# A change to a kernel

A Trainium2 kernel in Tile for eight cores. Each change is traced through the code before it is run; then its result is given, and at the end why.

## The inputs

From the reference program:

~~~python
kernel_name = 'mk_conv_attn_hybrid_d2_conv_nhwc512_r2_d53e91'
~~~

The reference program's inputs, by name, type and shape, before any split over the cores:

~~~text
x: bfloat16 [4, 32, 32, 256]
L0_conv_W_theta: bfloat16 [256, 32]
L0_conv_b_theta: bfloat16 [32]
L0_conv_W_phi: bfloat16 [256, 32]
L0_conv_b_phi: bfloat16 [32]
L0_conv_W_g: bfloat16 [256, 32]
L0_conv_b_g: bfloat16 [32]
L0_conv_W_out: bfloat16 [32, 256]
L0_conv_b_out: bfloat16 [256]
L1_attn_w_qkv: bfloat16 [768, 256]
L1_attn_w_out: bfloat16 [256, 256]
L1_attn_b_out: bfloat16 [256]
L1_ffn_W_gate: bfloat16 [256, 16]
L1_ffn_W1: bfloat16 [16, 256, 512]
L1_ffn_W2: bfloat16 [16, 512, 256]
~~~

## The kernel

This version passes the check below.

~~~python
import numpy as np
from concourse import bass, mybir
from concourse.libnrt import PhysicalAddress, get_dma_mask_from_physical, logical_to_physical_core_id
F16 = mybir.dt.float16
F32 = mybir.dt.float32
BF = mybir.dt.bfloat16
I32 = mybir.dt.int32
U32 = mybir.dt.uint32
AF = mybir.ActivationFunctionType
OP = mybir.AluOpType
AX = mybir.AxisListType
ET = mybir.EngineType
TB = 128
NOVF = 7
SCR = 1152
NCOL = SCR + TB
def input_shard_spec():
    return {"x": (("core_a", "core_b"), None, None, None)}
def _consts():
    c16 = np.zeros((128, 432), np.float16)
    c16[:, 0:128] = np.eye(128)
    c16[:, 128:256] = np.triu(np.ones((128, 128)), 1)
    for p in range(128):
        c16[p, 256 + p // 8] = 0.125
    c16[:, 272:288] = np.arange(16)
    c16[:, 288:296] = np.arange(128)[:, None] + 128 * np.arange(8)[None, :]
    c16[:, 304:432] = 2 * np.eye(128)
    return c16
def _peer(arm, r):
    dst = logical_to_physical_core_id(arm.logical - arm.logical % 8 + r, arm.node_id_4)
    pa = PhysicalAddress.from_phys(dst)
    return {"pid": pa.pnc, "routing_id": pa.rid, "dma_engine_mask": get_dma_mask_from_physical(arm.pa.phys, dst)}
def kernel(tc, ins, outs):
    nc = tc.nc
    T, A, V, G = nc.tensor, nc.scalar, nc.vector, nc.gpsimd
    import ml_dtypes
    c16_d = nc.inline_tensor(_consts(), name="c16_d")
    idb_d = nc.inline_tensor(np.eye(128).astype(ml_dtypes.bfloat16), name="idb_d")
    iota_d = nc.inline_tensor(np.tile(2 * np.arange(1024), (128, 1)).astype(np.float16), name="iota_d")
    o7_d = nc.inline_tensor(np.repeat(np.arange(NOVF), 16)[None, :].astype(np.float32), name="o7_d")
    pid = nc.partition_id([ET.SP])
    hb = pid % 2
    ob = 1 - hb
    with (
        tc.sbuf_pool(name="sb", bufs=1) as sb,
        tc.sbuf_pool(name="wk", bufs=2) as wk,
        tc.psum_pool(name="pu", bufs=2) as pu,
        tc.psum_pool(name="pg", bufs=4) as pg,
    ):
        def unit():
            return pu.tile([128, 2, 512], F32, name="u")
        def gbank(dt=F32):
            return pg.tile([128, 512 if dt == F32 else 1024], dt, name="g", tag="g")
        ones = sb.tile([128, 128], F16, name="ones")
        V.memset(ones[:], 1.0)
        sx = sb.tile([128, 1152], F16, name="sx")
        rx = sb.tile([128, 1152], F16, name="rx")
        Z = sb.tile([128, 4, 32], F16, name="Z")
        Zp = sb.tile([128, 4, 32], F16, name="Zp")
        every = sb.tile([128, 7, 1024], BF, name="every")
        A.preload_act_table_set("natural_log_exp_and_others")
        x_d = ins["x"][0].rearrange("h w c -> (h w) c")
        x = sb.tile([128, 8, 256], BF, name="x", tag="xx")
        idb = sb.tile([128, 128], BF, name="idb")
        nc.gpsimd.dma_start(out=idb[:], in_=idb_d[:, :])
        for i, r0 in enumerate((hb * 512, ob * 512)):
            nc.sync.dma_start(out=x[:, 4 * i:4 * i + 4], in_=x_d[bass.ds(r0, 512)].rearrange("(j p) c -> p j c", p=128))
        wtp = sb.tile([128, 3, 2, 32], BF, name="wtp")
        bcol = sb.tile([128, 2], BF, name="bcol")
        bg = sb.tile([32, 1], BF, name="bg")
        for i, n in enumerate(("theta", "phi", "g")):
            nc.scalar.dma_start(out=wtp[:, i], in_=ins[f"L0_conv_W_{n}"].rearrange("(k p) f -> p k f", p=128))
        for i, n in enumerate(("theta", "phi")):
            nc.scalar.dma_start(out=bcol[:, i:i + 1], in_=ins[f"L0_conv_b_{n}"][None, :, None].to_broadcast([4, 32, 1]))
        c16 = sb.tile([128, 432], F16, name="c16")
        nc.sync.dma_start(out=c16[:], in_=c16_d[:, :])
        idh, tri, avg, io16, sid, id2 = c16[:, 0:128], c16[:, 128:256], c16[:, 256:272], c16[:, 272:288], c16[:, 288:296], c16[:, 304:432]
        wo0 = sb.tile([33, 256], BF, name="wo0")
        nc.sync.dma_start(out=bg[:], in_=ins["L0_conv_b_g"][:, None])
        nc.sync.dma_start(out=wo0[0:32], in_=ins["L0_conv_W_out"][:, :])
        nc.sync.dma_start(out=wo0[32:33], in_=ins["L0_conv_b_out"][None, :])
        wr = sb.tile([128, 5, 256], BF, name="wr")
        for i, r0 in enumerate((hb * 128, ob * 128, 256 + hb * 128, 256 + ob * 128, 512 + hb * 128)):
            nc.sync.dma_start(out=wr[:, i], in_=ins["L1_attn_w_qkv"][bass.ds(r0, 128)])
        wor = sb.tile([128, 2, 2, 128], BF, name="wor")
        for i, r0 in enumerate((hb * 128, ob * 128)):
            nc.sync.dma_start(out=wor[:, :, i], in_=ins["L1_attn_w_out"][:, bass.ds(r0, 128)].rearrange("(k p) c -> p k c", p=128))
        bo1 = sb.tile([1, 256], BF, name="bo1")
        nc.sync.dma_start(out=bo1[:], in_=ins["L1_attn_b_out"][None, :])
        wg = sb.tile([128, 2, 16], BF, name="wg")
        nc.sync.dma_start(out=wg[:], in_=ins["L1_ffn_W_gate"].rearrange("(k p) e -> p k e", p=128))
        iota = sb.tile([128, 1024], F16, name="iota")
        o7 = sb.tile([1, NOVF, 16], F32, name="o7")
        nc.sync.dma_start(out=iota[:], in_=iota_d[:, :])
        nc.sync.dma_start(out=o7[:], in_=o7_d.rearrange("a (i e) -> a i e", e=16))
        W1 = sb.tile([128, 16, 2, 512], BF, name="W1")
        W2 = sb.tile([128, 16, 4, 256], BF, name="W2")
        def load_experts(lo, hi):
            for e in range(lo, hi, 4):
                nc.sync.dma_start(out=W1[:, e:e + 4], in_=ins["L1_ffn_W1"][e:e + 4].rearrange("e (k p) h -> p e k h", p=128))
                nc.sync.dma_start(out=W2[:, e:e + 4], in_=ins["L1_ffn_W2"][e:e + 4].rearrange("e (k p) h -> p e k h", p=128))
        load_experts(0, 8)
        onesb = sb.tile([1, 128], BF, name="onesb")
        G.memset(onesb[:], 1.0)
        epsc = sb.tile([128, 1], F32, name="epsc")
        V.memset(epsc[:], 1e-5)
        V.memset(every[:, 0:4], 0.0)
        G.memset(every[:, 4:7], 0.0)
        with tc.collective(replica_groups=[list(range(8))], shared_outs=[rx[:], Zp[:], every[:]], sems=9) as cc:
            _body(**locals())
def _body(tc, nc, T, A, V, G, cc, outs, sb, wk, unit, gbank, sx, rx, Z, Zp, every, x, idb, wtp, bcol, bg, idh, tri, avg, io16, sid, id2,
          wo0, wr, wor, bo1, wg, iota, o7, W1, W2, ones, onesb, epsc, load_experts, **_):
    s_x, s_z, *s_o = cc.sems
    def warm(n, lhsT=None):
        p = gbank()
        lhsT = ones[:] if lhsT is None else lhsT
        for i in range(n):
            m = T.matmul(p[0:lhsT.shape[-1]], lhsT=lhsT, rhs=ones[:, None, :].to_broadcast([128, 4, 128]), start=True, stop=True)
            tc.keep_in_program_order(m)
    warm(7)
    xT = sb.tile([128, 2, 1024], BF, name="xT", tag="x4")
    for half in range(2):
        p = gbank(BF)
        for k in range(2):
            for j in range(4):
                T.transpose(p[:, (4 * k + j) * 128:(4 * k + j + 1) * 128], x[:, half * 4 + j, k * 128:(k + 1) * 128], idb[:])
        V.tensor_copy(xT[:, 0, half * 512:(half + 1) * 512], p[:, 0:512])
        A.copy(xT[:, 1, half * 512:(half + 1) * 512], p[:, 512:1024])
    wrep = sb.tile([128, 2, 2, 4, 32], BF, name="wrep")
    for i in range(2):
        V.tensor_copy(wrep[:, i], wtp[:, i, :, None, :].to_broadcast([128, 2, 4, 32]))
    bf32 = sb.tile([128, 2], F32, name="bf32")
    V.tensor_copy(bf32[:], bcol[:, 0:2])
    th = sb.tile([128, 512], F16, name="th")
    ph = sb.tile([128, 1024], F16, name="ph")
    for i, half in ((0, 0), (1, 0), (1, 1)):
        p = gbank()
        for k in range(2):
            T.matmul(p[:], lhsT=wrep[:, i, k].rearrange("p r f -> p (r f)"), rhs=xT[:, k, half * 512:half * 512 + 512], start=k == 0, stop=k == 1)
        dst = (th if i == 0 else ph)[:, half * 512:half * 512 + 512]
        if half == 0 and i == 1:
            V.tensor_scalar(dst, p[:], bf32[:, i:i + 1], None, OP.add)
        else:
            A.activation(dst, p[:], AF.Identity, bias=bf32[:, i:i + 1])
    ga = sb.tile([128, 8, 33], F16, name="ga")
    G.memset(ga[:, :, 32:33], 1.0)
    bgl = sb.tile([32, 33], BF, name="bgl")
    wa = sb.tile([33, 257], F16, name="wa")
    def values(_):
        p = gbank()
        for c in range(8):
            for k in range(2):
                T.matmul(p[:, c * 32:c * 32 + 32], lhsT=xT[:, k, c * 128:c * 128 + 128], rhs=wtp[:, 2, k], start=k == 0, stop=k == 1)
        A.copy(ga[:, :, 0:32], p[:, 0:256].rearrange("p (c f) -> p c f", f=32))
        G.memset(bgl[:], 0.0)
        G.tensor_copy(bgl[:, 32:33], bg[:])
        G.memset(wa[0:32, 256:257], 0.0)
        G.memset(wa[32:33, 256:257], 1.0)
        G.tensor_copy(wa[0:32, 0:256], wo0[0:32])
        p = gbank()
        T.matmul(p[0:33, 0:256], lhsT=bgl[:], rhs=wo0[0:32], start=True, stop=True)
        V.tensor_tensor(wa[32:33, 0:256], p[32:33, 0:256], wo0[32:33], OP.add)
    t = sb.tile([128, 4, 256], F32, name="t")
    mv = sb.tile([128, 4, 2], F32, name="mv")
    rstd = sb.tile([128, 4], F32, name="rstd")
    xn = sb.tile([128, 4, 256], F16, name="xn", tag="n2")
    xnT = sx[:, 0:1024].rearrange("p (k n) -> p k n", k=2)
    xlT = sx[:, 1024:1152].rearrange("p (k n) -> p k n", k=2)
    def ln_stats(src, mv, rstd, c):
        st = wk.tile([128, 6], F32, name="st", bufs=4)
        V.bn_stats(st[:], src[:, c])
        V.bn_aggr(mv[:, c], st[:])
        lv = wk.tile([128, 1], F32, name="lv", bufs=4)
        A.activation(lv[:], mv[:, c, 1:2], AF.Ln, bias=epsc[:])
        A.activation(rstd[:, c:c + 1], lv[:], AF.Exp, scale=-0.5)
    def run(order, **stages):
        for w in order.split():
            stages[w[:-1]](int(w[-1]))
    es, ts = {}, {}
    def l0_scores(c):
        u = unit()
        for j in range(2):
            r = 32 * ((2 * c + j) % 4)
            T.matmul(u[:, j], lhsT=th[r:r + 32, c * 128:c * 128 + 128], rhs=ph[r:r + 32, j * 512:j * 512 + 512], start=True, stop=True)
        nm = wk.tile([128, 1], F32, name="nm", bufs=4)
        V.reduce_max(nm[:], u[:], AX.XY, negate=True)
        es[c] = e = wk.tile([128, 8, 128], F16, name="e0", bufs=3)
        A.activation(e[:].rearrange("p m n -> p (m n)"), u[:].rearrange("p j n -> p (j n)"), AF.Exp, bias=nm[:])
    def turn(c):
        p = gbank(F16)
        for m in range(8):
            T.transpose(p[:, m * 128:m * 128 + 128], es[c][:, m], idh)
        ts[c] = eT = wk.tile([128, 8, 128], F16, name="eT", bufs=3)
        return p, eT
    def l0_turn(c):
        p, eT = turn(c)
        if c % 2:
            V.tensor_copy(eT[:].rearrange("p m n -> p (m n)"), p[:])
        else:
            A.copy(eT[:].rearrange("p m n -> p (m n)"), p[:])
    def l0_pv(c):
        es[c] = p = gbank() if c < 2 else unit()[:, 0]
        for m in range(8):
            T.matmul(p[0:33, 0:128], lhsT=ga[:, m], rhs=ts[c][:, m], start=m == 0, stop=m == 7)
        ts[c] = oT = wk.tile([33, 128], F16, name="oT", bufs=3)
        V.tensor_copy(oT[:], p[0:33, 0:128])
    def l0_out(c):
        p, oT = es[c], ts[c]
        T.matmul(p[:, 128:385], lhsT=oT[:], rhs=wa[:], start=True, stop=True)
        rc = wk.tile([128, 1], F32, name="rc")
        V.reciprocal(rc[:], p[:, 384:385])
        V.scalar_tensor_tensor(t[:, c], p[:, 128:384], rc[:], x[:, c], OP.mult, OP.add)
        ln_stats(t, mv, rstd, c)
    def l0_norm(c):
        V.tensor_scalar(xn[:, c], t[:, c], mv[:, c, 0:1], rstd[:, c:c + 1], OP.subtract, OP.mult)
        p = gbank()
        pT = p[:, 0:128].bitcast(F16)
        for k in range(2):
            T.transpose(pT[:, k * 128:k * 128 + 128], xn[:, c, k * 128:k * 128 + 128], idh)
        for k in range(2):
            T.matmul(p[:, 128 + k * 16:144 + k * 16], lhsT=xn[:, c, k * 128:k * 128 + 128], rhs=avg, start=True, stop=True)
        A.copy(xnT[:, :, c * 128:c * 128 + 128], pT.rearrange("p (k n) -> p k n", k=2))
        V.tensor_copy(xlT[:, :, c * 16:c * 16 + 16], p[:, 128:160].rearrange("p (k n) -> p k n", k=2))
    wT = sb.tile([128, 5, 2, 128], BF, name="wT")
    woT = sb.tile([128, 2, 2, 128], BF, name="woT")
    def weights(j):
        p = gbank(BF)
        if j < 2:
            i0, n = ((0, 4), (4, 1))[j]
            for i in range(n):
                for k in range(2):
                    T.transpose(p[:, (i * 2 + k) * 128:(i * 2 + k + 1) * 128], wr[:, i0 + i, k * 128:(k + 1) * 128], idb[:])
            A.copy(wT[:, i0:i0 + n].rearrange("p i k c -> p (i k c)"), p[:, 0:n * 256])
        else:
            for g in range(2):
                for k in range(2):
                    T.transpose(p[:, (g * 2 + k) * 128:(g * 2 + k + 1) * 128], wor[:, k, g], idb[:])
            A.copy(woT[:].rearrange("p i k c -> p (i k c)"), p[:, 0:512])
    run("s0 s1 v0 w0 w1 h6 s2 t0 h1 s3 t1 h1 p0 t2 h1 o0 p1 h1 t3 n0 h1 o1 p2 h2 n1 o2 p3 h2 n2 o3 h5 n3",
        v=values, h=warm, s=l0_scores, t=l0_turn, p=l0_pv, o=l0_out, n=l0_norm, w=weights)
    for arm in tc.SwitchCoreId([ET.Pool], n=128):
        cc.remote_dma(rx[:], sx[:], remote_sem=s_x, **_peer(arm, arm.logical % 8 ^ 1))
    cc.wait_inc(s_x, 16, acquire=[rx[:]])
    after = sb.tile([1, 16], F16, name="after")
    nc.sync.dma_start(out=after[:], in_=rx[0:1, 0:16])
    load_experts(8, 16)
    pxnT = rx[:, 0:1024].rearrange("p (k n) -> p k n", k=2)
    pxlT = rx[:, 1024:1152].rearrange("p (k n) -> p k n", k=2)
    SC = 32 ** -0.5
    q = sb.tile([128, 2, 512], F16, name="q", tag="q2")
    kT = sb.tile([128, 1024], F16, name="kT", tag="k2")
    va = sb.tile([128, 8, 4, 33], F16, name="va")
    G.memset(va[:, :, :, 32:33], 1.0)
    for g in range(2):
        p = gbank()
        for k in range(2):
            T.matmul(p[:], lhsT=wT[:, g, k], rhs=xnT[:, k], start=k == 0, stop=k == 1)
        A.activation(q[:, g], p[:], AF.Copy, scale=SC)
    ql = sb.tile([128, 128], F16, name="ql")
    kl = sb.tile([128, 2, 128], F16, name="kl")
    def landmarks(half):
        lm = (xlT, pxlT)[half]
        p = gbank()
        for i, w in enumerate((0, 2, 3)):
            for k in range(2):
                T.matmul(p[:, i * 64:i * 64 + 64], lhsT=wT[:, w, k], rhs=lm[:, k], start=k == 0, stop=k == 1)
        hs = slice(half * 64, half * 64 + 64)
        A.activation(ql[:, hs], p[:, 0:64], AF.Copy, scale=SC)
        V.tensor_copy(kl[:, 0, hs], p[:, 64:128])
        V.tensor_copy(kl[:, 1, 64 - half * 64:128 - half * 64], p[:, 128:192])
    def keys(half):
        act = (xnT, pxnT)[half]
        p = gbank()
        for k in range(2):
            T.matmul(p[:], lhsT=wT[:, 2, k], rhs=act[:, k], start=k == 0, stop=k == 1)
        A.copy(kT[:, half * 512:half * 512 + 512], p[:])
    def vals(half):
        act = (xnT, pxnT)[half]
        p = gbank()
        for c4 in range(4):
            for k in range(2):
                T.matmul(p[:, c4 * 128:c4 * 128 + 128], lhsT=act[:, k, c4 * 128:c4 * 128 + 128], rhs=wT[:, 4, k], start=k == 0, stop=k == 1)
        V.tensor_copy(va[:, half * 4:half * 4 + 4, :, 0:32], p[:].rearrange("p (c h f) -> p c h f", c=4, h=4))
    NM1 = sb.tile([128, 2, 4, 4, 32], F16, name="NM1")
    G.memset(NM1[:], 0.0)
    nmh = [sb.tile([128, 2, 4, 4], F16, name=f"nmh{i}") for i in range(2)]
    def k1_max(i):
        half, pr = divmod(i, 2)
        u = unit()
        for j in range(2):
            r = 32 * (2 * pr + j)
            for g in range(2):
                o = 64 * (half ^ g)
                for c in range(4):
                    T.matmul(u[:, j, g * 256 + c * 64:g * 256 + c * 64 + 64], lhsT=q[r:r + 32, g, c * 128:c * 128 + 128], rhs=kl[r:r + 32, g, o:o + 64], start=True, stop=True)
        V.reduce_max(nmh[half][:, :, :, 2 * pr:2 * pr + 2].rearrange("p g c h -> p h g c"), u[:].rearrange("p j (g c m) -> p j g c m", g=2, c=4), AX.X, negate=True)
    landmarks(0)
    k1_max(0)
    keys(0)
    k1_max(1)
    vals(0)
    landmarks(1)
    weights(2)
    A2 = sb.tile([128, 4, 128], F16, name="A2")
    AT2 = sb.tile([128, 4, 128], F16, name="AT2")
    ic = sb.tile([128, 4], F32, name="ic")
    nic = sb.tile([128, 4], F32, name="nic")
    E2 = sb.tile([128, 4, 128], F32, name="E2")
    s2 = sb.tile([128, 4], F32, name="s2")
    k2p = [gbank() for _ in range(4)]
    nm2 = sb.tile([128, 4], F32, name="nm2")
    for h in range(4):
        r = 32 * h
        T.matmul(k2p[h][:, 0:128], lhsT=ql[r:r + 32], rhs=kl[r:r + 32, 0], start=True, stop=True)
    for h in range(4):
        V.reduce_max(nm2[:, h:h + 1], k2p[h][:, 0:128], AX.X, negate=True)
        A.activation(E2[:, h], k2p[h][:, 0:128], AF.Exp, bias=nm2[:, h:h + 1], accum_out=s2[:, h:h + 1])
    keys(1)
    vals(1)
    S = []
    def a2(_):
        r2 = sb.tile([128, 4], F32, name="r2")
        V.reciprocal(r2[:], s2[:])
        V.tensor_tensor(A2[:], E2[:], r2[:, :, None].to_broadcast([128, 4, 128]), OP.mult)
        p = gbank(F16)
        for h in range(4):
            T.transpose(p[:, h * 128:h * 128 + 128], A2[:, h], idh)
        A.copy(AT2[:], p[:, 0:512].rearrange("p (h c) -> p h c", h=4))
        p = gbank()
        T.matmul(p[:], lhsT=ones[:], rhs=A2[:].rearrange("p h c -> p (h c)"), start=True, stop=True)
        n1 = sb.tile([128, 4], F32, name="n1")
        V.reduce_max(n1[:], p[:].rearrange("p (h c) -> p h c", h=4), AX.X)
        V.reciprocal(ic[:], n1[:])
        V.tensor_scalar(nic[:], ic[:], -1.0, None, OP.mult)
    def s_step(i):
        p = gbank()
        a = S[-1] if i else AT2
        if i:
            T.matmul(p[:], lhsT=id2, rhs=a[:].rearrange("p h c -> p (h c)"), start=True, stop=False)
        for h in range(4):
            T.matmul(p[:, h * 128:h * 128 + 128], lhsT=a[:, h], rhs=a[:, h], start=i == 0, stop=h == 3 or i == 0)
        Sn = sb.tile([128, 4, 128], F16, name=f"S{i}", tag=f"S{i % 3}")
        pv = p[:].rearrange("p (h c) -> p h c", h=4)
        if i:
            A.copy(Sn[:], pv)
        else:
            V.tensor_tensor(Sn[:], pv, nic[:, :, None].to_broadcast([128, 4, 128]), OP.mult)
        S.append(Sn)
    Wc = sb.tile([128, 4, 32], F16, name="Wc0")
    def k3_scores(h):
        u = unit()
        r = 32 * h
        for j in range(2):
            T.matmul(u[:, j], lhsT=ql[r:r + 32], rhs=kT[r:r + 32, j * 512:j * 512 + 512], start=True, stop=True)
        nm = wk.tile([128, 1], F32, name="nm", bufs=4)
        V.reduce_max(nm[:], u[:], AX.XY, negate=True)
        es[h] = e = wk.tile([128, 8, 128], F16, name="e0", bufs=3)
        A.activation(e[:].rearrange("p m n -> p (m n)"), u[:].rearrange("p j n -> p (j n)"), AF.Exp, bias=nm[:])
    def k3_turn(h):
        p, eT = turn(h)
        if h % 2:
            V.tensor_copy(eT[:].rearrange("p m n -> p (m n)"), p[:])
        else:
            A.copy(eT[:].rearrange("p m n -> p (m n)"), p[:])
    def k3_v(h):
        p = gbank()
        for c in range(8):
            T.matmul(p[:, 0:33], lhsT=ts[h][:, c], rhs=va[:, c, h], start=c == 0, stop=c == 7)
        r3 = wk.tile([128, 1], F32, name="r3")
        V.reciprocal(r3[:], p[:, 32:33])
        V.tensor_scalar(Wc[:, h], p[:, 0:32], r3[:], None, OP.mult)
    B = [A2]
    def b_step(i):
        p = gbank()
        b = B[-1]
        T.matmul(p[:], lhsT=id2, rhs=b[:].rearrange("p h c -> p (h c)"), start=True, stop=False)
        for h in range(4):
            T.matmul(p[:, h * 128:h * 128 + 128], lhsT=S[i][:, h], rhs=b[:, h], start=False, stop=h == 3)
        Bn = sb.tile([128, 4, 128], F16, name=f"B{i}", tag=f"B{i % 2}")
        pv = p[:].rearrange("p (h c) -> p h c", h=4)
        if i % 2:
            A.copy(Bn[:], pv)
        else:
            V.tensor_copy(Bn[:], pv)
        B.append(Bn)
    def z_out(_):
        p = gbank()
        for h in range(4):
            T.matmul(p[:, h * 32:h * 32 + 32], lhsT=B[6][:, h], rhs=Wc[:, h], start=True, stop=True)
        V.tensor_tensor(Z[:], p[:, 0:128].rearrange("p (h c) -> p h c", h=4), ic[:, :, None].to_broadcast([128, 4, 32]), OP.mult)
    e1 = sb.tile([128, 2, 4, 512], F16, name="e1", tag="p8")
    nmT1 = sb.tile([128, 2, 512], F16, name="nmT1")
    rs = sb.tile([128, 2, 512], F32, name="rs", tag="x4")
    def k1_nm(g):
        V.tensor_tensor(NM1[:, g, :, :, 0], nmh[0][:, g], nmh[1][:, g], OP.min)
        p = gbank(F16)
        for c in range(4):
            T.transpose(p[:, c * 128:c * 128 + 128], NM1[:, g, c].rearrange("p h f -> p (h f)"), idh)
        A.copy(nmT1[:, g], p[:, 0:512])
    def k1_exp(i):
        g, pr = divmod(i, 2)
        u = unit()
        for j in range(2):
            r = 32 * (2 * pr + j)
            T.matmul(u[:, j], lhsT=ones[r:r + 32, :], rhs=nmT1[r:r + 32, g], start=True, stop=False)
            T.matmul(u[:, j], lhsT=kl[r:r + 32, g], rhs=q[r:r + 32, g], start=False, stop=True)
        A.activation(e1[:, g, 2 * pr:2 * pr + 2], u[:], AF.Exp)
    def k1_sum(g):
        p = gbank()
        for h in range(4):
            T.matmul(p[32 * h:32 * h + 32], lhsT=ones[:, 0:32], rhs=e1[:, g, h], start=True, stop=True)
        ls = wk.tile([128, 512], F32, name="ls", bufs=1)
        A.activation(ls[:], p[:], AF.Ln)
        A.activation(rs[:, g], ls[:], AF.Exp, scale=-1.0)
    run("h3 a0 c0 c1 h3 s0 c2 t0 b0 s1 c3 t1 b1 s2 v0 t2 b2 v1 s3 t3 v2 b3 s4 v3 b4 s5 m2 b5 z0 "
        "h1 m3 h1 n0 h1 n1 e0 e1 d0 e2 e3 d1",
        h=warm,
        c=k3_scores, a=a2, s=s_step, t=k3_turn, v=k3_v, b=b_step, z=z_out, m=k1_max, n=k1_nm, e=k1_exp, d=k1_sum)
    for arm in tc.SwitchCoreId([ET.Pool], n=128):
        cc.remote_dma(Zp[:], Z[:], remote_sem=s_z, **_peer(arm, arm.logical % 8 ^ 1))
    cc.wait_inc(s_z, 16, acquire=[Zp[:]])
    aT = sb.tile([128, 2, 512], F16, name="aT")
    def k1_z(g):
        p = gbank()
        for h in range(4):
            T.matmul(p[32 * h:32 * h + 32], lhsT=(Z, Zp)[g][:, h], rhs=e1[:, g, h], start=True, stop=True)
        V.tensor_tensor(aT[:, g], p[:], rs[:, g], OP.mult)
    run("z0 z1", z=k1_z)
    t2 = sb.tile([128, 4, 256], F32, name="t2")
    mv2 = sb.tile([128, 4, 2], F32, name="mv2")
    rstd2 = sb.tile([128, 4], F32, name="rstd2")
    xn2 = sb.tile([128, 4, 256], F16, name="xn2", tag="n2")
    xn2T = sb.tile([128, 2, 512], F16, name="xn2T", tag="k2")
    lg = sb.tile([128, 4, 16], F32, name="lgt")
    m8 = sb.tile([128, 4, 8], F32, name="m8")
    i8 = sb.tile([128, 4, 8], U32, name="i8")
    def l1_out(c):
        p = gbank()
        T.matmul(p[:, 0:256], lhsT=onesb[:], rhs=bo1[:], start=True, stop=False)
        for g in range(2):
            T.matmul(p[:, 0:256], lhsT=aT[:, g, c * 128:c * 128 + 128], rhs=woT[:, g].rearrange("p k c -> p (k c)"), start=False, stop=g == 1)
        V.tensor_tensor(t2[:, c], p[:, 0:256], t[:, c], OP.add)
        ln_stats(t2, mv2, rstd2, c)
    def l1_norm(c):
        V.tensor_scalar(xn2[:, c], t2[:, c], mv2[:, c, 0:1], rstd2[:, c:c + 1], OP.subtract, OP.mult)
        p = gbank()
        pT = p[:, 0:128].bitcast(F16)
        for k in range(2):
            T.transpose(pT[:, k * 128:k * 128 + 128], xn2[:, c, k * 128:k * 128 + 128], idh)
        A.copy(xn2T[:, :, c * 128:c * 128 + 128], pT.rearrange("p (k n) -> p k n", k=2))
        ts[c] = p
    def l1_logits(c):
        p = ts[c]
        for k in range(2):
            T.matmul(p[:, 128:144], lhsT=xn2T[:, k, c * 128:c * 128 + 128], rhs=wg[:, k], start=k == 0, stop=k == 1)
        A.copy(lg[:, c], p[:, 128:144])
        V.max(m8[:, c], lg[:, c])
        V.max_index(i8[:, c], m8[:, c], lg[:, c])
    run("o0 o1 n0 o2 n1 g0 o3 n2 g1 n3 g2 g3", o=l1_out, n=l1_norm, g=l1_logits)
    idxf = sb.tile([128, 4, 2], F16, name="idxf")
    V.tensor_copy(idxf[:], i8[:, :, 0:2])
    oh = sb.tile([128, 2, 4, 16], F16, name="oh")
    for kk in range(2):
        V.tensor_tensor(oh[:, kk], io16[:, None, :].to_broadcast([128, 4, 16]), idxf[:, :, kk:kk + 1].to_broadcast([128, 4, 16]), OP.is_equal)
    M = sb.tile([128, 4, 16], F16, name="M")
    V.tensor_tensor(M[:], oh[:, 0], oh[:, 1], OP.add)
    dl = sb.tile([128, 4, 16], F32, name="dl")
    V.tensor_tensor(dl[:], lg[:], m8[:, :, 0:1].to_broadcast([128, 4, 16]), OP.subtract)
    ex = sb.tile([128, 4, 16], F32, name="ex")
    A.activation(ex[:], dl[:], AF.Exp)
    gl = sb.tile([1, 1], F32, name="gl")
    A.activation(gl[:], ex[0:1, 0, 0:1], AF.Gelu)
    p = gbank()
    for c in range(4):
        T.matmul(p[:, 64:80], lhsT=ones[:], rhs=M[:, c], start=c == 0, stop=c == 3)
    for c in range(4):
        for c2 in range(c):
            T.matmul(p[:, c * 16:c * 16 + 16], lhsT=ones[:], rhs=M[:, c2], start=c2 == 0, stop=False)
        T.matmul(p[:, c * 16:c * 16 + 16], lhsT=tri, rhs=M[:, c], start=c == 0, stop=True)
    cnt = sb.tile([128, 17], F32, name="cnt")
    V.memset(cnt[:, 0:1], 0.0)
    V.tensor_copy(cnt[:, 1:17], p[:, 64:80])
    inc_ = sb.tile([128, 17], F32, name="incl")
    V.tensor_tensor_scan(inc_[:], cnt[:], cnt[:], 0.0, OP.add, OP.bypass)
    off = inc_[:, 0:16]
    base = sb.tile([128, 4, 16], F32, name="base")
    V.tensor_tensor(base[:], p[:, 0:64].rearrange("p (c e) -> p c e", c=4), off[:, None, :].to_broadcast([128, 4, 16]), OP.add)
    tmp = sb.tile([128, 2, 4, 16], F32, name="tmp")
    V.tensor_tensor(tmp[:], base[:, None].to_broadcast([128, 2, 4, 16]), oh[:], OP.mult)
    pos = sb.tile([128, 2, 4], F32, name="pos")
    V.reduce_sum(pos[:], tmp[:], AX.X)
    psn = sb.tile([128, 4], F32, name="psn")
    V.scalar_tensor_tensor(psn[:], pos[:, 0], -1.0, pos[:, 1], OP.mult, OP.subtract)
    pdf = sb.tile([128, 4], F32, name="pdf")
    V.tensor_tensor(pdf[:], pos[:, 0], pos[:, 1], OP.subtract)
    V.scalar_tensor_tensor(pdf[:], pdf[:], -1.0, pdf[:], OP.mult, OP.max)
    V.tensor_scalar(pos[:], pos[:], 2.0, None, OP.mult)
    rint = sb.tile([1, 17 + 2 * NOVF], I32, name="rint")
    V.tensor_copy(rint[:, 0:16], off[0:1])
    P = sb.tile([128, 4, 1024], F16, name="P", tag="p8")
    for c in range(4):
        pa = wk.tile([128, 1024], F16, name="pa", tag="e0", bufs=3)
        if c % 2:
            A.activation(pa[:], iota[:], AF.Abs, bias=psn[:, c:c + 1])
            V.tensor_scalar(P[:, c], pa[:], pdf[:, c:c + 1], None, OP.is_equal)
        else:
            V.tensor_scalar(P[:, c], iota[:], pos[:, 0, c:c + 1], None, OP.is_equal)
            V.tensor_scalar(pa[:], iota[:], pos[:, 1, c:c + 1], None, OP.is_equal)
            V.tensor_tensor(P[:, c], P[:, c], pa[:], OP.add)
    xs = sb.tile([128, 2, NCOL], F16, name="xs")
    ys = sb.tile([128, 2, NCOL], F16, name="ys")
    G.memset(xs[:, :, 1024:NCOL], 0.0)
    us = [unit(), unit()]
    warm(12, M[:, 0])
    for c in range(4):
        for half in range(2):
            for k in range(2):
                T.matmul(us[half][:, k], lhsT=xn2[:, c, k * 128:k * 128 + 128], rhs=P[:, c, half * 512:half * 512 + 512], start=c == 0, stop=c == 3)
    for half in range(2):
        A.copy(xs[:, 0, half * 512:half * 512 + 512], us[half][:, 0])
        V.tensor_copy(xs[:, 1, half * 512:half * 512 + 512], us[half][:, 1])
    sm = sb.tile([128, 4], F32, name="sm")
    V.reduce_sum(sm[:], ex[:], AX.X)
    V.reciprocal(sm[:], sm[:])
    V.tensor_tensor(ex[:], ex[:], M[:], OP.mult)
    Gt = sb.tile([128, 4, 16], F16, name="Gt")
    V.tensor_tensor(Gt[:], ex[:], sm[:, :, None].to_broadcast([128, 4, 16]), OP.mult)
    B8 = [128, 8, 16]
    Es = sb.tile(B8, F32, name="Es")
    El = sb.tile(B8, F32, name="El")
    V.tensor_tensor(Es[:], sid[:, :, None].to_broadcast(B8), off[:, None, :].to_broadcast(B8), OP.is_ge)
    V.tensor_tensor(El[:], sid[:, :, None].to_broadcast(B8), inc_[:, None, 1:17].to_broadcast(B8), OP.is_ge)
    G.tensor_tensor(Es[:], Es[:], El[:], OP.subtract)
    c1 = cnt[0:1, 1:17]
    ov = sb.tile([1, 16], F32, name="ov")
    ov2 = sb.tile([1, 16], F32, name="ov2")
    G.tensor_scalar(ov[:], c1, 128.5, None, OP.is_gt)
    for th_ in (256.5, 384.5):
        G.tensor_scalar(ov2[:], c1, th_, None, OP.is_gt)
        G.tensor_tensor(ov[:], ov[:], ov2[:], OP.add)
    oi = sb.tile([1, 16], F32, name="oi")
    V.tensor_tensor_scan(oi[:], ov[:], ov[:], 0.0, OP.add, OP.bypass)
    ox = sb.tile([1, 16], F32, name="ox")
    G.tensor_tensor(ox[:], oi[:], ov[:], OP.subtract)
    B7 = [1, NOVF, 16]
    ge = sb.tile(B7, F32, name="ge")
    V.tensor_tensor(ge[:], o7[:], ox[:, None, :].to_broadcast(B7), OP.is_ge)
    lt = sb.tile(B7, F32, name="lt")
    V.tensor_tensor(lt[:], o7[:], oi[:, None, :].to_broadcast(B7), OP.is_lt)
    sel = sb.tile(B7, F32, name="sel")
    G.tensor_tensor(sel[:], ge[:], lt[:], OP.mult)
    sA = sb.tile(B7, F32, name="sA")
    G.tensor_tensor(sA[:], o7[:], ox[:, None, :].to_broadcast(B7), OP.subtract)
    G.tensor_scalar(sA[:], sA[:], 128.0, 128.0, OP.mult, OP.add)
    cm = sb.tile([1, 16], F32, name="cm")
    G.tensor_scalar(cm[:], c1, -128.0, None, OP.add)
    V.tensor_tensor(sA[:], sA[:], cm[:, None, :].to_broadcast(B7), OP.min)
    G.tensor_tensor(sA[:], sA[:], off[0:1, None, :].to_broadcast(B7), OP.add)
    G.tensor_tensor(sA[:], sA[:], sel[:], OP.mult)
    se = sb.tile(B7, F32, name="se")
    G.tensor_tensor(se[:], sel[:], io16[0:1, None, :].to_broadcast(B7), OP.mult)
    ri = sb.tile([1, 1 + 2 * NOVF], F32, name="ri")
    V.tensor_copy(ri[:, 0:1], oi[:, 15:16])
    V.reduce_sum(ri[:, 1:1 + NOVF], sA[:], AX.X)
    V.reduce_sum(ri[:, 1 + NOVF:], se[:], AX.X)
    V.tensor_copy(rint[:, 16:], ri[:])
    def vload(ap, **kw):
        return nc.values_load_multi_w_load_instructions(ap, skip_runtime_bounds_check_because="offsets are sums of counts that add to 1024", **kw)[1]
    PT = sb.tile([128, 8, 512], F16, name="PT")
    gs = sb.tile([128, 8], F32, name="gs")
    W1s = [sb.tile([128, 2, 512], BF, name=f"W1s{i}") for i in range(2)]
    W2s = [sb.tile([128, 4, 256], BF, name=f"W2s{i}") for i in range(2)]
    def fetch(i):
        V.tensor_copy(W1s[i % 2][:], W1[:, bass.ds(exq[i], 1)].rearrange("p a k h -> p (a k) h"))
        V.tensor_copy(W2s[i % 2][:], W2[:, bass.ds(exq[i], 1)].rearrange("p a k h -> p (a k) h"))
    hov = [sb.tile([128, 4, TB], F16, name=f"hov{i}") for i in range(2)]
    def ffn1(w, o, h=None):
        u = gbank()
        for hc in range(4):
            for k in range(2):
                T.matmul(u[:, hc * 128:hc * 128 + 128], lhsT=w[:, k, hc * 128:hc * 128 + 128], rhs=xs[:, k, bass.ds(o, TB)], start=k == 0, stop=k == 1)
        h = h or wk.tile([128, 4, TB], F16, name="h")
        A.activation(h[:], u[:].rearrange("p (c n) -> p c n", c=4), AF.Gelu)
        return h
    def ffn2(w, o, h):
        y = gbank()
        for dc in range(2):
            for k in range(4):
                T.matmul(y[:, dc * 128:dc * 128 + 128], lhsT=w[:, k, dc * 128:dc * 128 + 128], rhs=h[:, k], start=k == 0, stop=k == 3)
        V.tensor_copy(ys[:, :, bass.ds(o, TB)], y[:, 0:256].rearrange("p (k n) -> p k n", k=2))
    offp = vload(rint[0:1, 0:16], engines=[ET.PE, ET.DVE], min_val=0, max_val=1024)
    (nov,) = vload(rint[0:1, 16:17], min_val=0, max_val=NOVF)
    stp = vload(rint[0:1, 17:17 + NOVF], engines=[ET.PE, ET.DVE], min_val=0, max_val=1024)
    exq = vload(rint[0:1, 17 + NOVF:], engines=[ET.DVE], min_val=0, max_val=15)
    hs = {}
    for e in range(16):
        hs[e] = ffn1(W1[:, e], offp[e])
        if e:
            ffn2(W2[:, e - 1], offp[e - 1], hs.pop(e - 1))
        if 1 <= e <= 4:
            c = e - 1
            p = unit()[:].rearrange("p a b -> p (a b)").bitcast(F16)[:, 0:1024]
            for s in range(8):
                T.transpose(p[:, s * 128:s * 128 + 128], P[:, c, s * 128:s * 128 + 128], idh)
            V.tensor_copy(PT[:, :, c * 128:c * 128 + 128], p.rearrange("p (s t) -> p s t", s=8))
        elif e == 5:
            u = unit()[:, 0]
            for s in range(8):
                for c in range(4):
                    T.matmul(u[:, s * 16:s * 16 + 16], lhsT=P[:, c, s * 128:s * 128 + 128], rhs=Gt[:, c], start=c == 0, stop=c == 3)
            V.tensor_tensor(Es[:], Es[:], u[:, 0:128].rearrange("p (s e) -> p s e", s=8), OP.mult)
            V.reduce_sum(gs[:], Es[:], AX.X)
        elif e in (9, 11):
            fetch((e - 9) // 2)
    def overflow(i, w2, o, h):
        if i == NOVF:
            ffn2(w2, o, h)
            return
        with tc.If(nov > i) as c:
            if i >= 2:
                fetch(i)
            h2 = ffn1(W1s[i % 2], stp[i], hov[i % 2])
            ffn2(w2, o, h)
            overflow(i + 1, W2s[i % 2], stp[i], h2)
        with c.Else():
            ffn2(w2, o, h)
    overflow(0, W2[:, 15], offp[15], hs.pop(15))
    ysl = sb.tile([128, 8, 256], F16, name="ysl", tag="xx")
    for s4 in range(2):
        p = gbank(F16)
        for i in range(4):
            s = 4 * s4 + i
            for k in range(2):
                T.transpose(p[:, (2 * i + k) * 128:(2 * i + k + 1) * 128], ys[:, k, s * 128:s * 128 + 128], idh)
            if s % 2:
                A.activation(ysl[:, s], p[:, i * 256:i * 256 + 256], AF.Copy, scale=gs[:, s:s + 1])
            else:
                V.tensor_scalar(ysl[:, s], p[:, i * 256:i * 256 + 256], gs[:, s:s + 1], None, OP.mult)
    oc = sb.tile([128, 1024], BF, name="oc", tag="q2")
    acc = [unit(), unit()]
    for s in range(6):
        for c in range(4):
            T.matmul(acc[c // 2][:, c % 2, 0:256], lhsT=PT[:, s, c * 128:c * 128 + 128], rhs=ysl[:, s], start=s == 0, stop=False)
    o_d = outs[0].rearrange("b h w c -> (b h w) c").rearrange("(r j p) c -> p r j c", p=128, j=4)
    for c in range(4):
        p = acc[c // 2][:, c % 2, 0:256]
        for s in (6, 7):
            T.matmul(p, lhsT=PT[:, s, c * 128:c * 128 + 128], rhs=ysl[:, s], start=False, stop=s == 7)
        V.tensor_tensor(oc[:, c * 256:c * 256 + 256], p, t2[:, c], OP.add)
    for arm in tc.SwitchCoreId([ET.Pool], n=512):
        r = arm.logical % 8
        if r:
            cc.remote_dma(every[:, r - 1], oc[:], remote_sem=s_o[r - 1], **_peer(arm, 0))
        else:
            for k in range(7):
                cc.wait_inc(s_o[k], 16 if k < 3 else 8, acquire=[every[:, k]])
    for r, eng in ((0, nc.sync), (1, nc.sync), (2, nc.scalar), (3, nc.sync), (4, nc.scalar), (5, nc.sync), (6, nc.scalar), (7, nc.sync)):
        src = every[:, r - 1] if r else oc[:]
        eng.dma_start(out=o_d[:, r], in_=src.rearrange("p (j c) -> p j c", j=4))
~~~

## The check

Each version is built for the chip and then run in the instruction-level simulator with its race detector on. The run must end, and the outputs must be finite and agree with the reference within bounds. A version can fail by a data race, a semaphore race, a deadlock, NaN or inf, wrong values, a read of memory that it has not written, or a refusal by the build. The simulator fills memory that was never written with NaN and refuses most reads of bytes that still belong to an earlier tile. Tile gives a tile its slot at its first write; tiles of one tag take their slots in the order in which the code first writes them, while other ready work may be reordered; a deadlock over slots is found when the kernel is built.

## Change 1, to the kernel above

~~~diff
--- before.py
+++ after.py
@@ -236,7 +236,7 @@
                 for k in range(2):
                     T.transpose(p[:, (g * 2 + k) * 128:(g * 2 + k + 1) * 128], wor[:, k, g], idb[:])
             A.copy(woT[:].rearrange("p i k c -> p (i k c)"), p[:, 0:512])
-    run("s0 s1 v0 w0 w1 h6 s2 t0 h1 s3 t1 h1 p0 t2 h1 o0 p1 h1 t3 n0 h1 o1 p2 h2 n1 o2 p3 h2 n2 o3 h5 n3",
+    run("s0 s1 v0 w0 w1 h6 s2 t0 h1 s3 t1 h1 p0 t2 h1 o0 p1 h1 t3 n0 h1 o1 p2 h2 n1 o2 p3 h2 n2 o3 h4 n3",
         v=values, h=warm, s=l0_scores, t=l0_turn, p=l0_pv, o=l0_out, n=l0_norm, w=weights)
     for arm in tc.SwitchCoreId([ET.Pool], n=128):
         cc.remote_dma(rx[:], sx[:], remote_sem=s_x, **_peer(arm, arm.logical % 8 ^ 1))
@@ -246,11 +246,15 @@
     load_experts(8, 16)
     pxnT = rx[:, 0:1024].rearrange("p (k n) -> p k n", k=2)
     pxlT = rx[:, 1024:1152].rearrange("p (k n) -> p k n", k=2)
+    class _InOrder:
+        def __getattr__(self, name):
+            return lambda *a, **k: tc.keep_in_program_order(getattr(V, name)(*a, **k))
+    VP = _InOrder()
     SC = 32 ** -0.5
     q = sb.tile([128, 2, 512], F16, name="q", tag="q2")
     kT = sb.tile([128, 1024], F16, name="kT", tag="k2")
     va = sb.tile([128, 8, 4, 33], F16, name="va")
-    G.memset(va[:, :, :, 32:33], 1.0)
+    G.memset(va[:, :, :, 32:33], -1.0)
     for g in range(2):
         p = gbank()
         for k in range(2):
@@ -266,8 +270,8 @@
                 T.matmul(p[:, i * 64:i * 64 + 64], lhsT=wT[:, w, k], rhs=lm[:, k], start=k == 0, stop=k == 1)
         hs = slice(half * 64, half * 64 + 64)
         A.activation(ql[:, hs], p[:, 0:64], AF.Copy, scale=SC)
-        V.tensor_copy(kl[:, 0, hs], p[:, 64:128])
-        V.tensor_copy(kl[:, 1, 64 - half * 64:128 - half * 64], p[:, 128:192])
+        A.copy(kl[:, 0, hs], p[:, 64:128])
+        A.copy(kl[:, 1, 64 - half * 64:128 - half * 64], p[:, 128:192])
     def keys(half):
         act = (xnT, pxnT)[half]
         p = gbank()
@@ -280,7 +284,7 @@
         for c4 in range(4):
             for k in range(2):
                 T.matmul(p[:, c4 * 128:c4 * 128 + 128], lhsT=act[:, k, c4 * 128:c4 * 128 + 128], rhs=wT[:, 4, k], start=k == 0, stop=k == 1)
-        V.tensor_copy(va[:, half * 4:half * 4 + 4, :, 0:32], p[:].rearrange("p (c h f) -> p c h f", c=4, h=4))
+        VP.tensor_copy(va[:, half * 4:half * 4 + 4, :, 0:32], p[:].rearrange("p (c h f) -> p c h f", c=4, h=4))
     NM1 = sb.tile([128, 2, 4, 4, 32], F16, name="NM1")
     G.memset(NM1[:], 0.0)
     nmh = [sb.tile([128, 2, 4, 4], F16, name=f"nmh{i}") for i in range(2)]
@@ -293,17 +297,15 @@
                 o = 64 * (half ^ g)
                 for c in range(4):
                     T.matmul(u[:, j, g * 256 + c * 64:g * 256 + c * 64 + 64], lhsT=q[r:r + 32, g, c * 128:c * 128 + 128], rhs=kl[r:r + 32, g, o:o + 64], start=True, stop=True)
-        V.reduce_max(nmh[half][:, :, :, 2 * pr:2 * pr + 2].rearrange("p g c h -> p h g c"), u[:].rearrange("p j (g c m) -> p j g c m", g=2, c=4), AX.X, negate=True)
+        VP.reduce_max(nmh[half][:, :, :, 2 * pr:2 * pr + 2].rearrange("p g c h -> p h g c"), u[:].rearrange("p j (g c m) -> p j g c m", g=2, c=4), AX.X, negate=True)
     landmarks(0)
     k1_max(0)
     keys(0)
-    k1_max(1)
     vals(0)
+    warm(2)
     landmarks(1)
-    weights(2)
     A2 = sb.tile([128, 4, 128], F16, name="A2")
     AT2 = sb.tile([128, 4, 128], F16, name="AT2")
-    ic = sb.tile([128, 4], F32, name="ic")
     nic = sb.tile([128, 4], F32, name="nic")
     E2 = sb.tile([128, 4, 128], F32, name="E2")
     s2 = sb.tile([128, 4], F32, name="s2")
@@ -313,25 +315,25 @@
         r = 32 * h
         T.matmul(k2p[h][:, 0:128], lhsT=ql[r:r + 32], rhs=kl[r:r + 32, 0], start=True, stop=True)
     for h in range(4):
-        V.reduce_max(nm2[:, h:h + 1], k2p[h][:, 0:128], AX.X, negate=True)
+        VP.reduce_max(nm2[:, h:h + 1], k2p[h][:, 0:128], AX.X, negate=True)
         A.activation(E2[:, h], k2p[h][:, 0:128], AF.Exp, bias=nm2[:, h:h + 1], accum_out=s2[:, h:h + 1])
     keys(1)
-    vals(1)
+    k1_max(1)
     S = []
     def a2(_):
         r2 = sb.tile([128, 4], F32, name="r2")
-        V.reciprocal(r2[:], s2[:])
-        V.tensor_tensor(A2[:], E2[:], r2[:, :, None].to_broadcast([128, 4, 128]), OP.mult)
+        VP.reciprocal(r2[:], s2[:])
+        VP.tensor_tensor(A2[:], E2[:], r2[:, :, None].to_broadcast([128, 4, 128]), OP.mult)
         p = gbank(F16)
         for h in range(4):
             T.transpose(p[:, h * 128:h * 128 + 128], A2[:, h], idh)
         A.copy(AT2[:], p[:, 0:512].rearrange("p (h c) -> p h c", h=4))
-        p = gbank()
+        es["n1"] = p = gbank()
         T.matmul(p[:], lhsT=ones[:], rhs=A2[:].rearrange("p h c -> p (h c)"), start=True, stop=True)
+    def n1_max(_):
         n1 = sb.tile([128, 4], F32, name="n1")
-        V.reduce_max(n1[:], p[:].rearrange("p (h c) -> p h c", h=4), AX.X)
-        V.reciprocal(ic[:], n1[:])
-        V.tensor_scalar(nic[:], ic[:], -1.0, None, OP.mult)
+        VP.reduce_max(n1[:], es["n1"][:].rearrange("p (h c) -> p h c", h=4), AX.X, negate=True)
+        VP.reciprocal(nic[:], n1[:])
     def s_step(i):
         p = gbank()
         a = S[-1] if i else AT2
@@ -344,7 +346,7 @@
         if i:
             A.copy(Sn[:], pv)
         else:
-            V.tensor_tensor(Sn[:], pv, nic[:, :, None].to_broadcast([128, 4, 128]), OP.mult)
+            VP.tensor_tensor(Sn[:], pv, nic[:, :, None].to_broadcast([128, 4, 128]), OP.mult)
         S.append(Sn)
     Wc = sb.tile([128, 4, 32], F16, name="Wc0")
     def k3_scores(h):
@@ -353,13 +355,13 @@
         for j in range(2):
             T.matmul(u[:, j], lhsT=ql[r:r + 32], rhs=kT[r:r + 32, j * 512:j * 512 + 512], start=True, stop=True)
         nm = wk.tile([128, 1], F32, name="nm", bufs=4)
-        V.reduce_max(nm[:], u[:], AX.XY, negate=True)
+        VP.reduce_max(nm[:], u[:], AX.XY, negate=True)
         es[h] = e = wk.tile([128, 8, 128], F16, name="e0", bufs=3)
         A.activation(e[:].rearrange("p m n -> p (m n)"), u[:].rearrange("p j n -> p (j n)"), AF.Exp, bias=nm[:])
     def k3_turn(h):
         p, eT = turn(h)
         if h % 2:
-            V.tensor_copy(eT[:].rearrange("p m n -> p (m n)"), p[:])
+            VP.tensor_copy(eT[:].rearrange("p m n -> p (m n)"), p[:])
         else:
             A.copy(eT[:].rearrange("p m n -> p (m n)"), p[:])
     def k3_v(h):
@@ -367,8 +369,8 @@
         for c in range(8):
             T.matmul(p[:, 0:33], lhsT=ts[h][:, c], rhs=va[:, c, h], start=c == 0, stop=c == 7)
         r3 = wk.tile([128, 1], F32, name="r3")
-        V.reciprocal(r3[:], p[:, 32:33])
-        V.tensor_scalar(Wc[:, h], p[:, 0:32], r3[:], None, OP.mult)
+        VP.reciprocal(r3[:], p[:, 32:33])
+        VP.tensor_scalar(Wc[:, h], p[:, 0:32], r3[:], None, OP.mult)
     B = [A2]
     def b_step(i):
         p = gbank()
@@ -381,18 +383,18 @@
         if i % 2:
             A.copy(Bn[:], pv)
         else:
-            V.tensor_copy(Bn[:], pv)
+            VP.tensor_copy(Bn[:], pv)
         B.append(Bn)
     def z_out(_):
         p = gbank()
         for h in range(4):
             T.matmul(p[:, h * 32:h * 32 + 32], lhsT=B[6][:, h], rhs=Wc[:, h], start=True, stop=True)
-        V.tensor_tensor(Z[:], p[:, 0:128].rearrange("p (h c) -> p h c", h=4), ic[:, :, None].to_broadcast([128, 4, 32]), OP.mult)
+        VP.tensor_tensor(Z[:], p[:, 0:128].rearrange("p (h c) -> p h c", h=4), nic[:, :, None].to_broadcast([128, 4, 32]), OP.mult)
     e1 = sb.tile([128, 2, 4, 512], F16, name="e1", tag="p8")
     nmT1 = sb.tile([128, 2, 512], F16, name="nmT1")
     rs = sb.tile([128, 2, 512], F32, name="rs", tag="x4")
     def k1_nm(g):
-        V.tensor_tensor(NM1[:, g, :, :, 0], nmh[0][:, g], nmh[1][:, g], OP.min)
+        VP.tensor_tensor(NM1[:, g, :, :, 0], nmh[0][:, g], nmh[1][:, g], OP.min)
         p = gbank(F16)
         for c in range(4):
             T.transpose(p[:, c * 128:c * 128 + 128], NM1[:, g, c].rearrange("p h f -> p (h f)"), idh)
@@ -412,8 +414,9 @@
         ls = wk.tile([128, 512], F32, name="ls", bufs=1)
         A.activation(ls[:], p[:], AF.Ln)
         A.activation(rs[:, g], ls[:], AF.Exp, scale=-1.0)
-    run("h3 a0 c0 c1 h3 s0 c2 t0 b0 s1 c3 t1 b1 s2 v0 t2 b2 v1 s3 t3 v2 b3 s4 v3 b4 s5 m2 b5 z0 "
-        "h1 m3 h1 n0 h1 n1 e0 e1 d0 e2 e3 d1",
+    run("h3 a0 x1 c0 s0 y0 h2 c1 s1 t0 c2 b0 s2 t1 c3 b1 s3 v0 m2 t2 b2 v1 s4 m3 t3 v2 b3 n0 s5 b4 e0 n1 v3 b5 z0 "
+        "e1 d0 w2 e2 e3 d1",
+        x=vals, y=n1_max, w=weights,
         h=warm,
         c=k3_scores, a=a2, s=s_step, t=k3_turn, v=k3_v, b=b_step, z=z_out, m=k1_max, n=k1_nm, e=k1_exp, d=k1_sum)
     for arm in tc.SwitchCoreId([ET.Pool], n=128):
~~~

### Trace

1. Hunks in order.
 - Run string of layer 0: `h5` becomes `h4`; one fewer warm matmul in a `g` bank.
 - `_InOrder`/`VP` added; a wrapper over `V`. The `va` ones column becomes `-1.0`.
 - `landmarks`: two `kl` copies move from Vector to Scalar.
 - `vals`, `k1_max`, `nm2`, `k3_*`, `b_step`, `k1_nm`: `V` becomes `VP`.
 - Prologue: `k1_max(1)` moves after `keys(1)`, `vals(1)` and `weights(2)` move into the run string, `warm(2)` is added, and `ic` is dropped.
 - `a2` is split: the bank with column sums is kept in `es["n1"]`, and `n1_max` writes `n1` and `nic`.
 - `s_step`: only `VP`. `z_out`: `ic` becomes `nic`.
 - Second run string reordered, with stages `x`, `y`, `w` added.

2. Does the wrapper resolve? `__getattr__` closes over `tc` and `V`, both parameters of `_body`, and returns `tc.keep_in_program_order(...)` of the instruction. The same call is used in `warm` on a matmul's result, and no caller uses the value returned by `VP`. The wrapper alters no operand, only the freedom to reorder.

3. Are the signs consistent? With `-1.0` in column 32, `k3_v` gets p[:, 32] = -sum, so `r3` = -1/sum and `Wc` = -(PV)/sum. In `n1_max`, `reduce_max(..., negate=True)` gives -max, and its reciprocal is -1/max, so `nic` keeps its old meaning. `z_out` multiplies a negative `Wc` by a negative `nic`: the product equals the old one. `va` has no other reader than `k3_v`, and `ic` had none outside `z_out` and `a2`. The signs cancel.

4. Scalar copies of `kl`: the source is PSUM fp32, the destination SBUF fp16. The Trainium skill's PSUM page lets ScalarE read PSUM, so the operands are legal.

5. Does the moved `k1_max(1)` read the right `kl`? It is half 0, pr 1: g=0 uses o=0 and g=1 uses o=64. `landmarks(0)` wrote `kl[:, 0, 0:64]` and, with 64 - 0 = 64, `kl[:, 1, 64:128]`. Both are written earlier. `m2` and `m3` (half 1) use o=64 for g=0 and o=0 for g=1, from `landmarks(1)`. All four calls come before `n0`, so `nmh` is complete there.

6. Moved `vals(1)`: `x1` comes before `v0`, the first reader of `va` chunks 4 to 7. Moved `weights(2)`: `w2` comes before `l1_out` reads `woT`. Both are written in time.

7. Who writes `nic`, and when? The writer is now only `VP.reciprocal(nic[:], n1[:])` inside `n1_max`, stage `y`. Before, it was written at the end of `a2`, stage `a`. `run` splits the string and calls each stage in turn. First trips: `h3`, `a0`, `x1`, `c0`, `s0`, `y0`.
 - `a0`: writes `r2`, `A2`, `AT2` and the PSUM bank of `es["n1"]`. It does not write `nic`.
 - `x1`: writes `va`. `c0`: writes `nm` and `e0`.
 - `s0`: i = 0, a = `AT2`; four matmuls with start=True; then, since i is 0, `VP.tensor_tensor(Sn[:], pv, nic[:, :, None].to_broadcast([128, 4, 128]), OP.mult)`.
 - `y0`: writes `n1`, then `nic`.
So `s0` emits its read of `nic` before `y0` emits the first and only write of it.

8. Can anything still put the write first? Tile follows read-after-write from accesses already traced. When `s0` is traced, `nic` has no writer, so no dependence on the reciprocal can form; the later write is instead a write after that read. Both are `VP` instructions, so `keep_in_program_order` pins the read ahead as well. The tile has its own tag in `sb`, with no aliasing writer under that name. Is there an earlier write of `nic` in the prologue? The lines show only `nic = sb.tile([128, 4], F32, name="nic")`, which writes nothing and gives no slot. The read therefore has no bytes written for it on any schedule.

9. What follows from it? `nic` has no slot at that read, because the slot comes with the first write. If the reader is nevertheless placed, the bytes are NaN in `S0`, and NaN spreads through every `S`, every `B` and `Z`. The underlying fact is a read of a tile nobody has written; whether it surfaces as a refused read, as NaN or as a scheduling failure lies in unseen builder behaviour.

10. Remaining places: banks of tag `g` (4). `a0` takes two, `x1` one, `s0` one; the `es["n1"]` bank is released by the reduce in `y0`, which the code has before `h2`. The first bank of `a0` is freed by `A.copy(AT2...)`. No slot cycle comes from this.

11. `S` tags with i % 3: `s3` takes the slot of `S0`, after `b0`, and `s4` that of `S1`, after `b1`. `s5` takes that of `S2`, after `b2`. `b3`, `b4`, `b5` read `S3`, `S4`, `S5`, which are live. `e0` has three buffers: `c3` follows `t0`. `eT` has three: `t3` follows `v0`. All orders hold.

12. Tail: `e0` follows `n0`, `e1` comes before `d0`, `n1` comes before `e2` and `e3`, then `d1`. `e1` reads `nmT1[:, 0]`, and `nmT1[:, 1]` is written before `e2`. The `Z` send comes after `z0`. Nothing fails here.

13. Ranking: one certain fault was found, `s0` reading `nic` ahead of `y0`, with no schedule that mends it. The signs, banks, tags and moved reads hold. The forecast is a failure as a read of unwritten memory, with NaN as the nearest other form.

Verdict before the run: it reads memory that it has not written, or goes out of bounds (chance of passing: 3 in 100).

### Result

The version read memory that it had not written, or went out of bounds.

~~~text
concourse.bass_interp.WorkerFailure: Worker process crashed during simulation: 7 (exit code 1), 8 (exit code 1)
Worker 7 raised RuntimeError: Attempt to read data for sbuf tensor nic_695 (id: 82) accessed memory that's uninitialized
(The other workers' errors are in this exception's `raised`, and on stderr.)
~~~

## Trying a fix

Steps 7 and 8 of the trace already found this fault. The `nic` of `nic_695`, reported by worker 7, is the tile that `s0` multiplies by before `y0` first writes it; 8 is the other worker that exited. The repair puts `y0` between `a0` and `s0`, keeping the split.

~~~diff
--- before.py
+++ after.py
@@ -415,5 +415,5 @@
         A.activation(ls[:], p[:], AF.Ln)
         A.activation(rs[:, g], ls[:], AF.Exp, scale=-1.0)
-    run("h3 a0 x1 c0 s0 y0 h2 c1 s1 t0 c2 b0 s2 t1 c3 b1 s3 v0 m2 t2 b2 v1 s4 m3 t3 v2 b3 n0 s5 b4 e0 n1 v3 b5 z0 "
+    run("h3 a0 x1 c0 y0 s0 h2 c1 s1 t0 c2 b0 s2 t1 c3 b1 s3 v0 m2 t2 b2 v1 s4 m3 t3 v2 b3 n0 s5 b4 e0 n1 v3 b5 z0 "
         "e1 d0 w2 e2 e3 d1",
         x=vals, y=n1_max, w=weights,
~~~

`y0` needs only the column sums that `a0` leaves in `es["n1"]`, so both pinned Vector instructions precede the multiply in `s0`, which then waits for `nic`. The swap puts the reduce that releases that `g` bank ahead of `s0` in the code, so no slot cycle comes from it. The `S`, `B`, `e0` and `eT` rotations keep their order. The remaining risk is a second fault in the reordered string that the early stop hid. Chance of passing: 93 in 100.

The patched version passed the check.

The run confirms that `y0` before `s0` removes the refused read and that no second fault was hidden behind it; the patched version was not run on a chip. The patch cures the fault: it orders the write before its reader, adds no wait beyond that dependence, and keeps the split and the rest of the change. `y0` directly after `a0` would also do by the code; no run tested that.

## Why change 1 failed

Most reads of a tile must follow, in trace order, a write of the bytes they read; Tile builds the dependence only from writes already traced. The rule comes from the code's trace order and from the message. In the starting kernel, `a2` wrote `nic` itself, and `a0` preceded `s0`.

A chip would be harmed too (not run): by the code, `S0` would be scaled by whatever lay in `nic` before the reciprocal, and every later `S`, then `Z`, follows from it.

The trace in hindsight. The forecast was right. Steps 7 and 8 decided it, and both hold.

Step 9 left the form open, between "a refused read", NaN and "a scheduling failure", as it rested on unseen builder behaviour. The result settles that: the program was built, and the simulator refused the read. The patched version supports the rest, since it keeps the sign changes, the Scalar copies, the moved `vals(1)` and `weights(2)`, and the order of the stages apart from `y0`.

To carry over. When a change splits a helper into stages called from an order string, expand the string and check, for each tile whose write moved to the new stage, that this stage comes before the first stage that reads the tile.
